# A change to a kernel

A Trainium2 kernel in raw Bass. Each change is traced through the code before it is run; then its result is given, and at the end why.

## The inputs

From the reference program:

~~~python
kernel_name = 'mk_flamingo_gated_d1_seqx_r4_9a58f6'
~~~

The reference program's inputs, by name, type and shape:

~~~text
x: float32 [32, 256, 256]
ctx_1024: float32 [32, 256, 256]
g_xattn: float32 [1]
g_ffn: float32 [1]
L0_xattn_Wq: float32 [256, 256]
L0_xattn_bq: float32 [256]
L0_xattn_Wk: float32 [256, 256]
L0_xattn_bk: float32 [256]
L0_xattn_Wv: float32 [256, 256]
L0_xattn_bv: float32 [256]
L0_xattn_Wo: float32 [256, 256]
L0_xattn_bo: float32 [256]
L0_ffn_router_w: float32 [8, 256]
L0_ffn_wg: float32 [8, 256, 1024]
L0_ffn_wu: float32 [8, 256, 1024]
L0_ffn_wd: float32 [8, 1024, 256]
~~~

## The kernel

This version passes the check below. Parts that the changes do not touch are left out, as marked.

~~~python
from contextlib import ExitStack
import concourse.bass as bass
from concourse import mybir
P = 128
F32 = mybir.dt.float32
F16 = mybir.dt.float16
I32 = mybir.dt.int32
U32 = mybir.dt.uint32
ALU = mybir.AluOpType
ACT = mybir.ActivationFunctionType
AX_X = mybir.AxisListType.X
B, S, D = 32, 256, 256
H, HD = 16, 16
N = B * S
E, F = 8, 1024
K = 2
CAP = int(1.25 * N / E)
T = N // P
TC = S // P
KC = D // P
HM = H // KC
FC = F // P
EPS = 1e-5
QK_SCALE = 16.0
M_SCALE = QK_SCALE * QK_SCALE
SM_SCALE = 1.0 / HD ** 0.5
KROWS = 96
MROW = KROWS
ROW = D + E
SPARE = P
SLOTS = CAP // P
KEPT = 100.0
PRO, TRIPS, NBUF = 6, 8, 3
LAG_B, LAG_C, LAG_D = 1, 2, 4
STEPS = B + LAG_D + 1
T_USES = (0, 0, LAG_D)
P_USES = (0, 0, LAG_D, LAG_B)
M_USES = (LAG_B + 1, LAG_D + 1, LAG_B)
def due(n):
    return not isinstance(n, int) or n > 0
def active(i, lag):
    return not isinstance(i, int) or 0 <= i - lag < B
def uses(i, lags, k):
    if isinstance(i, int):
        return sum(min(max(i - lag, 0), B) for lag in lags) + sum(active(i, lag) for lag in lags[:k])
    return i * len(lags) + (k - sum(lags))
def run(eng, step):
    for i in range(PRO):
        step(i, i % NBUF, i // NBUF)
    with eng.Fori(0, TRIPS) as trip:
        for r in range(NBUF):
            step(trip * NBUF + (PRO + r), r, trip + PRO // NBUF)
    for i in range(PRO + TRIPS * NBUF, STEPS):
        step(i, i % NBUF, i // NBUF)
def lagged(r, turn, lag):
    q = (r - lag) // NBUF
    return (r - lag) % NBUF, turn + q
def wide(ap, n):
    return ap.unsqueeze(1).to_broadcast([ap.shape[0], n, ap.shape[1]])
def attention(nc, dram, wsel, ident, raw):
    x, ctx, out, rows, rsum, rinv = (dram[k] for k in ("x", "ctx", "out", "rows", "rsum", "rinv"))
    NPT = 4
    with ExitStack() as es:
        def sb(name, shape, dt=F32):
            return es.enter_context(nc.sbuf_tensor(name, shape, dt))
        def pb(name):
            return es.enter_context(nc.psum_tensor(name, [P, 512], F32))
        def sem(name):
            return es.enter_context(nc.semaphore(name))
# ... lines 70 to 88 left out
        mhalf = sb("mhalf", [P, TC])
        xt = sb("xt", [P, NBUF, TC, D])
        ct = sb("ct", [P, NBUF, TC, D])
        st1 = sb("st1", [P, TC, 6])
        mv1 = sb("mv1", [P, TC, 2])
# ... lines 94 to 96 left out
        zT = sb("zT", [P, KC, S])
        cT = sb("cT", [P, NBUF, KC, S])
        q32 = sb("q32", [P, KC, S])
        k32 = sb("k32", [P, KC, S])
# ... lines 101 to 103 left out
        kl = sb("kl", [P, KC, S], F16)
        qa = [sb(f"qa{n}", [P, HM, KC, S], F16) for n in range(NBUF)]
        ka = [sb(f"ka{n}", [P, HM, KC, S], F16) for n in range(NBUF)]
        va = sb("va", [P, NBUF, TC, H, 2 * HD])
        mx = sb("mx", [P, TC, H])
        mrow = sb("mrow", [HM, KC, S], F16)
# ... lines 110 to 112 left out
        rec = sb("rec", [P, H * S // P])
        uc = sb("uc", [P, NBUF, KC, S])
        rb = sb("rb", [P, NBUF, KC, S])
        xr = sb("xr", [P, TC, D])
        xb = sb("xb", [P, TC, D])
# ... lines 118 to 147 left out
        waited = sem("waited")
        fixed = [sem(f"fixed{n}") for n in range(NBUF)]
        raw_in0 = sem("raw_in0")
        router_tp = sem("router_tp")
        t_mm, t_out = sem("t_mm"), sem("t_out")
        p_mm, p_out = sem("p_mm"), sem("p_out")
        m_mm, m_out = sem("m_mm"), sem("m_out")
        x_in = [sem(f"x_in{n}") for n in range(NBUF)]
        c_in = [sem(f"c_in{n}") for n in range(NBUF)]
        st1_done = sem("st1_done")
        mv1_done = sem("mv1_done")
        ve1_done = sem("ve1_done")
        rs1_done = sem("rs1_done")
        z_done = sem("z_done")
        qh_done = sem("qh_done")
        kh_done = sem("kh_done")
# ... lines 164 to 186 left out
        mv2_done = sem("mv2_done")
        ve2_done = sem("ve2_done")
        rs2_done = sem("rs2_done")
        z2_done = sem("z2_done")
        top_done = sem("top_done")
        tix_done = sem("tix_done")
        tif_done = sem("tif_done")
        ntop_done = sem("ntop_done")
        ex_done = sem("ex_done")
        dn0_done = sem("dn0_done")
        dn_done = sem("dn_done")
        w1_done = sem("w1_done")
        w2_done = sem("w2_done")
        oh_done = sem("oh_done")
        ow_done = sem("ow_done")
        hit_done = sem("hit_done")
        wt_done = sem("wt_done")
        wsel_done = sem("wsel_done")
        rows_out = sem("rows_out")
        N_CONST = 16 * (3 + H + 1 + 2 * KC + 3)
        POOL_CONSTS = 6
        FIXED = 5
        DVE_CONSTS = 6
        def token_rows(t, b, width):
            return t[bass.ts(b, TC), :, 0:width].rearrange("c p n -> p c n")
        block = es.enter_context(nc.Block())
        def alone(eng):
            eng.sem_inc(waited, 1)
        @block.sync
        def _(sp):
            for dst, src in ((wq_raw, dram["wq"]), (wk_raw, dram["wk"]), (wv_sb, dram["wv"])):
                sp.dma_start(dst[:], src.rearrange("(c p) n -> p c n", p=P)).then_inc(const_in, 16)
            for s in range(H):
                c, g, j = s // 8, (s // 4) % 2, s % 4
                p0 = 32 * j + HD * g
                sp.dma_start(wo_sb[p0:p0 + HD, c, :], dram["wo"][s * HD:(s + 1) * HD, :]).then_inc(const_in, 16)
            sp.dma_start(rt_rows[:], dram["router"]).then_inc(const_in, 16)
            with nc.allow_non_contiguous_dma(reason="256 bias values onto partitions, once"):
                for dst, src in ((bq_raw, dram["bq"]), (bk_raw, dram["bk"])):
                    for a in range(KC):
                        sp.dma_start(dst[:, a:a + 1], src[a * P:(a + 1) * P].rearrange("(m d) -> d m", m=HM)
                                     .unsqueeze(2)).then_inc(const_in, 16)
            for dst, src in ((bv_sb, dram["bv"]), (bo_sb, dram["bo"]), (g_raw, dram["g_xattn"])):
                sp.dma_start(dst[:], src.partition_broadcast(P)).then_inc(const_in, 16)
            sp.dma_start(xt[:, 0, :, :], token_rows(x, 0, D)).then_inc(x_in[0], 16)
            sp.dma_start(ct[:, 0, :, :], token_rows(ctx, 0, D)).then_inc(c_in[0], 16)
            def step(i, r, turn):
                if active(i, -1):
                    if due(i - 1):
                        sp.wait_ge(z_done, i - 1)
                    alone(sp)
                    sp.dma_start(xt[:, (r + 1) % NBUF, :, :], token_rows(x, i + 1, D)).then_inc(x_in[(r + 1) % NBUF], 16)
                    if due(i - 1):
                        sp.wait_ge(t_mm, uses(i - 2, T_USES, 1) + 1)
                    alone(sp)
                    sp.dma_start(ct[:, (r + 1) % NBUF, :, :], token_rows(ctx, i + 1, D)).then_inc(c_in[(r + 1) % NBUF], 16)
                if active(i, LAG_C + 1):
                    b = i - LAG_C - 1
                    rr, _ = lagged(r, turn, LAG_C + 1)
                    sp.wait_ge(u_done, 2 * b + 2)
                    for g in range(2):
                        sp.dma_start(rsum.rearrange("(j a c q) -> a j c q", j=4, a=2, c=KC)[g],
                                     u[HD:P:32, g:4:2, :]).then_inc(den_out, 16)
                    if due(b - 2):
                        sp.wait_ge(an_done, b - 2)
                    for g in range(2):
                        for j in range(4):
                            p0 = 32 * j + HD * g
                            sp.dma_start(uc[p0:p0 + HD, rr, :, :], u[32 * j:32 * j + HD, g:4:2, :]).then_inc(uc_in, 16)
                    sp.wait_ge(den_out, 32 * (b + 1))
                    if due(b):
                        sp.wait_ge(rec_done, b)
                    alone(sp)
                    sp.dma_start(den[:], rsum.rearrange("(p n) -> p n", p=P)).then_inc(den_in, 16)
                if active(i, LAG_B + 1):
                    b = i - LAG_B - 1
                    rr, _ = lagged(r, turn, LAG_B + 1)
                    sp.wait_ge(m_out, uses(i, M_USES, 0) + 1)
                    alone(sp)
                    sp.dma_start(qa[rr][MROW:MROW + 1, :, 1, :], mrow[:, 1, :]).then_inc(m_stack[1], 16)
                if active(i, LAG_D - 1):
                    b = i - LAG_D + 1
                    if due(b):
                        sp.wait_ge(xb_done, b)
                    alone(sp)
                    sp.dma_start(xr[:], token_rows(x, b, D)).then_inc(xr_in, 16)
                if active(i, 0):
                    sp.wait_ge(qh_done, i + 1)
                    alone(sp)
                    if isinstance(i, int) and i < NBUF:
                        sp.wait_ge(fixed[i], FIXED)
                    if due(i - 2):
                        sp.wait_ge(k_sc, H * (i - 2))
                    alone(sp)
                    sp.dma_start(qa[r][0:HD, :, :, :], qh[:]).then_inc(q_stack, 16)
                    sp.dma_start(qa[r][2 * HD:3 * HD, :, :, :], qh[:]).then_inc(q_stack, 16)
                    sp.wait_ge(ql_done, i + 1)
                    alone(sp)
                    sp.dma_start(qa[r][HD:2 * HD, :, :, :], ql[:]).then_inc(q_stack, 16)
                if active(i, 0):
                    sp.wait_ge(kh_done, i + 1)
                    alone(sp)
                    sp.dma_start(ka[r][0:HD, :, :, :], kh[:]).then_inc(k_stack, 16)
                    sp.dma_start(ka[r][HD:2 * HD, :, :, :], kh[:]).then_inc(k_stack, 16)
                    sp.wait_ge(kl_done, i + 1)
                    alone(sp)
                    sp.dma_start(ka[r][2 * HD:3 * HD, :, :, :], kl[:]).then_inc(k_stack, 16)
                if active(i, LAG_D + 1):
                    b = i - LAG_D - 1
                    sp.wait_ge(wt_done, b + 1)
                    alone(sp)
                    sp.dma_start(token_rows(rows, b, ROW), zr[:]).then_inc(rows_out, 16)
                if active(i, LAG_D):
                    b = i - LAG_D
                    sp.wait_ge(x1_done, b + 1)
                    alone(sp)
                    sp.dma_start(token_rows(out, b, D), x1[:]).then_inc(x1_out, 16)
                if active(i, LAG_B):
                    rr, _ = lagged(r, turn, LAG_B)
                    sp.wait_ge(m_out, uses(i, M_USES, 2) + 1)
                    alone(sp)
                    sp.dma_start(qa[rr][MROW:MROW + 1, :, 0, :], mrow[:, 0, :]).then_inc(m_stack[0], 16)
                if active(i, LAG_C + 1):
                    b = i - LAG_C - 1
                    rr, _ = lagged(r, turn, LAG_C + 1)
                    sp.wait_ge(rec_done, b + 1)
                    alone(sp)
                    if due(b):
                        sp.wait_ge(rb_in, 16 * b)
                    alone(sp)
                    sp.dma_start(rinv.rearrange("(p n) -> p n", p=P), rec[:]).then_inc(rec_out, 16)
                    sp.wait_ge(rec_out, 16 * (b + 1))
                    alone(sp)
                    sp.dma_start(rb[:, rr, :, :], rinv.rearrange("(j n) -> j n", j=8).unsqueeze(1)
                                 .to_broadcast([8, HD, KC * S])).then_inc(rb_in, 16)
            run(sp, step)
            for n in range(PREP):
                load_weights(sp, dram, raw, 0, n, raw_in0)
            sp.wait_ge(raw_in0, 48)
            sp.wait_ge(x1_out, 16 * B)
            sp.wait_ge(rows_out, 16 * B)
        @block.gpsimd
        def _(pool):
            nc.gpsimd.memset(ident[:], 0.0).then_inc(const_pool, 1)
            pool.wait_ge(const_pool, 1)
            nc.gpsimd.affine_select(out=ident[:], in_=ident[:], compare_op=ALU.not_equal, fill=1.0, base=0,
                                    pattern=[[-1, P]], channel_multiplier=1).then_inc(const_pool, 1)
            nc.gpsimd.iota(iota_e[:], [[1, E]], base=0, channel_multiplier=0,
                           allow_small_or_imprecise_dtypes=True).then_inc(const_pool, 1)
            nc.gpsimd.memset(eps_sb[:], EPS).then_inc(const_pool, 1)
            nc.gpsimd.memset(mhalf[:], -0.5).then_inc(const_pool, 1)
            nc.gpsimd.memset(va[:, :, :, :, HD:2 * HD], 1.0).then_inc(const_pool, 1)
            pool.wait_ge(const_pool, POOL_CONSTS)
            pool.wait_ge(const_dve, DVE_CONSTS)
            def row_scales(b):
                pool.wait_ge(mv1_done, b + 1)
                if due(b):
                    pool.wait_ge(z_done, b)
                nc.gpsimd.tensor_tensor(ve1[:], mv1[:, :, 1], eps_sb[:], ALU.add).then_inc(ve1_done, 1)
                pool.wait_ge(ve1_done, b + 1)
                nc.gpsimd.tensor_tensor(rs1[:], ve1[:], mhalf[:], ALU.pow).then_inc(rs1_done, 1)
            row_scales(0)
            def fixed_rows(n):
                pool.wait_ge(rs1_done, n + 1)
                count = 0
                for t, row0, row1, value in ((qa[n], 32, 64, 0.0), (ka[n], 32, 64, 0.0), (qa[n], 64, 96, 0.0),
                                             (ka[n], 64, 96, 0.0), (ka[n], MROW, MROW + 1, -M_SCALE)):
                    if count:
                        pool.wait_ge(fixed[n], count)
                    if value:
                        nc.gpsimd.memset(t[row0:row1, :, :, :], value).then_inc(fixed[n], 1)
                    else:
                        nc.gpsimd.memset(t[row0:row1, :, :, :].bitcast(F32), 0.0).then_inc(fixed[n], 1)
                    count += 1
                pool.wait_ge(fixed[n], count)
            def step(i, r, turn):
                if isinstance(i, int) and i < NBUF:
                    fixed_rows(i)
                if active(i, LAG_D):
                    b = i - LAG_D
                    rr, _ = lagged(r, turn, LAG_D)
                    pool.wait_ge(uc_in, 128 * (b + 1))
                    pool.wait_ge(rb_in, 16 * (b + 1))
                    if due(b):
                        pool.wait_ge(p_mm, uses(i - 1, P_USES, 2) + 1)
                    nc.gpsimd.tensor_tensor(an[:], uc[:, rr, :, :], rb[:, rr, :, :], ALU.mult).then_inc(an_done, 1)
                    pool.wait_ge(xr_in, 16 * (b + 1))
                    if due(b):
                        pool.wait_ge(x1_done, b)
                    nc.gpsimd.tensor_tensor(xb[:], xr[:], wide(bo_g[:], TC), ALU.add).then_inc(xb_done, 1)
                if active(i, 0):
                    pool.wait_ge(qh_done, i + 1)
                    if due(i):
                        pool.wait_ge(q_stack, 48 * i)
                    nc.gpsimd.tensor_tensor(ql[:], q32[:], qh[:], ALU.subtract).then_inc(ql_done, 1)
                    pool.wait_ge(kh_done, i + 1)
                    if due(i):
                        pool.wait_ge(k_stack, 48 * i)
                    nc.gpsimd.tensor_tensor(kl[:], k32[:], kh[:], ALU.subtract).then_inc(kl_done, 1)
                if active(i, LAG_D):
                    b = i - LAG_D
                    pool.wait_ge(mv2_done, b + 1)
                    if due(b):
                        pool.wait_ge(z2_done, b)
                    nc.gpsimd.tensor_tensor(ve2[:], mv2[:, :, 1], eps_sb[:], ALU.add).then_inc(ve2_done, 1)
                    pool.wait_ge(ve2_done, b + 1)
                    nc.gpsimd.tensor_tensor(rs2[:], ve2[:], mhalf[:], ALU.pow).then_inc(rs2_done, 1)
                if active(i, -1):
                    row_scales(i + 1)
            run(pool, step)
        @block.tensor
        def _(pe):
            pe.wait_ge(const_pool, POOL_CONSTS)
            pe.wait_ge(const_in, N_CONST)
            for c in range(KC):
                last = nc.tensor.transpose(ps_m[:, c * E:(c + 1) * E], rt_rows[:, c * P:(c + 1) * P], ident[0:E, 0:E])
            last.then_inc(router_tp, 1)
            pe.wait_ge(const_dve, DVE_CONSTS)
            def transposes(src):
                for kc in range(KC):
                    for c in range(TC):
                        last = nc.tensor.transpose(ps_t[:, kc * S + c * P:kc * S + (c + 1) * P],
                                                   src[:, c, kc * P:(kc + 1) * P], ident[:])
                return last
            def step(i, r, turn):
                bB, bC, bD = i - LAG_B, i - LAG_C, i - LAG_D
                rB, _ = lagged(r, turn, LAG_B)
                rC, _ = lagged(r, turn, LAG_C)
                def free(out_sem, lags, k):
                    n = uses(i, lags, k)
                    if due(n):
                        pe.wait_ge(out_sem, n)
                def scores(s):
                    if s == 0:
                        pe.wait_ge(q_stack, 48 * (bB + 1))
                        pe.wait_ge(k_stack, 48 * (bB + 1))
                    n = H * bB + s - 1
                    if due(n):
                        pe.wait_ge(mx_done, n)
                    for c in range(TC):
                        last = nc.tensor.matmul(ps_s[s % 2][:, c * S:(c + 1) * S],
                                                qa[rB][0:KROWS, s % HM, s // HM, c * P:(c + 1) * P],
                                                ka[rB][0:KROWS, s % HM, s // HM, :], start=True, stop=True)
                    last.then_inc(s_mm, 1)
                def key_scores(s):
                    if s % HM == 0:
                        pe.wait_ge(m_stack[s // HM], 16 * (bC + 1))
                    n = H * bC + s - 1
                    if due(n):
                        pe.wait_ge(p_done, n)
                    for c in range(TC):
                        last = nc.tensor.matmul(ps_k[s % 2][:, c * S:(c + 1) * S],
                                                ka[rC][0:KROWS + 1, s % HM, s // HM, c * P:(c + 1) * P],
                                                qa[rC][0:KROWS + 1, s % HM, s // HM, :], start=True, stop=True)
                    last.then_inc(k_sc, 1)
                def p_v(s):
                    pe.wait_ge(p_done, H * bC + s + 1)
                    if s == 0:
                        pe.wait_ge(p_out, uses(i - 1, P_USES, 3) + 1)
                    n = 2 * bC + s // 8
                    if s % 8 == 0 and due(n):
                        pe.wait_ge(u_done, n)
                    j, g = s % 4, (s // 4) % 2
                    for c in range(TC):
                        last = nc.tensor.matmul(ps_v[32 * j:32 * j + 32, g * S:(g + 1) * S],
                                                va[:, rC, c, s, :], pT[:, s % NPT, c, :],
                                                start=(c == 0), stop=(c == TC - 1))
                    last.then_inc(pv_done, 1)
                def max_rows(k, half, b):
                    free(m_out, M_USES, k)
                    pe.wait_ge(mx_done, H * b + HM * (half + 1))
                    for c in range(TC):
                        last = nc.tensor.transpose(ps_m[0:HM, c * P:(c + 1) * P],
                                                   mx[:, c, half * HM:(half + 1) * HM], ident[:])
                    last.then_inc(m_mm, 1)
                for s in range(H + 2):
                    if s < H and active(i, LAG_B):
                        scores(s)
                    if s < H and active(i, LAG_C):
                        key_scores(s)
                    if s == 0 and active(i, 0):
                        pe.wait_ge(z_done, i + 1)
                        free(t_out, T_USES, 0)
                        transposes(z).then_inc(t_mm, 1)
                    if s == 2 and active(i, LAG_B + 1):
                        max_rows(0, 1, bB - 1)
                    if s == 2 and active(i, 0):
                        pe.wait_ge(t_out, uses(i, T_USES, 0) + 1)
                        free(p_out, P_USES, 0)
                        for m in range(KC):
                            for c in range(KC):
                                last = nc.tensor.matmul(ps_p[:, m * S:(m + 1) * S], wq_sb[:, c, m * P:(m + 1) * P], zT[:, c, :],
                                                        start=(c == 0), stop=(c == KC - 1))
                        last.then_inc(p_mm, 1)
                    if s == 2 and active(i, 0):
                        pe.wait_ge(c_in[r], 16 * (turn + 1))
                        free(t_out, T_USES, 1)
                        transposes(ct[:, r]).then_inc(t_mm, 1)
                    if s == 5 and active(i, 0):
                        pe.wait_ge(t_out, uses(i, T_USES, 1) + 1)
                        free(p_out, P_USES, 1)
                        for m in range(KC):
                            for c in range(KC):
                                last = nc.tensor.matmul(ps_p[:, m * S:(m + 1) * S], wk_sb[:, c, m * P:(m + 1) * P], cT[:, r, c, :],
                                                        start=(c == 0), stop=(c == KC - 1))
                        last.then_inc(p_mm, 1)
                    if s == 9 and active(i, LAG_D):
                        pe.wait_ge(an_done, bD + 1)
                        free(p_out, P_USES, 2)
                        for c in range(TC):
                            for kc in range(KC):
                                last = nc.tensor.matmul(ps_p[:, c * D:(c + 1) * D], an[:, kc, c * P:(c + 1) * P],
                                                        wo_sb[:, kc, :], start=(kc == 0), stop=(kc == KC - 1))
                        last.then_inc(p_mm, 1)
                    if s == 10 and active(i, LAG_B):
                        max_rows(2, 0, bB)
                    if s == 14 and active(i, LAG_B):
                        free(p_out, P_USES, 3)
                        for c in range(TC):
                            for kc in range(KC):
                                last = nc.tensor.matmul(ps_p[:, c * D:(c + 1) * D], cT[:, rB, kc, c * P:(c + 1) * P],
                                                        wv_sb[:, kc, :], start=(kc == 0), stop=(kc == KC - 1))
                        last.then_inc(p_mm, 1)
                    if s == 15 and active(i, LAG_D):
                        pe.wait_ge(z2_done, bD + 1)
                        free(t_out, T_USES, 2)
                        transposes(zr).then_inc(t_mm, 1)
                    if s == 4 and active(i, LAG_D + 1):
                        pe.wait_ge(t_out, uses(i - 1, T_USES, 2) + 1)
                        free(m_out, M_USES, 1)
                        for c in range(TC):
                            for kc in range(KC):
                                last = nc.tensor.matmul(ps_m[:, c * E:(c + 1) * E], z2T[:, kc, c * P:(c + 1) * P],
                                                        rt_sb[:, kc, :], start=(kc == 0), stop=(kc == KC - 1))
                        last.then_inc(m_mm, 1)
                    if s >= 2 and active(i, LAG_C):
                        p_v(s - 2)
            run(pe, step)
        @block.scalar
        def _(act):
            act.wait_ge(const_in, N_CONST)
            nc.scalar.activation(g_tanh[:], g_raw[:], ACT.Tanh).then_inc(gate_ready, 1)
            act.wait_ge(const_dve, DVE_CONSTS)
            def step(i, r, turn):
                bB, bC, bD = i - LAG_B, i - LAG_C, i - LAG_D
                def max_out(k, half, b):
                    act.wait_ge(m_mm, uses(i, M_USES, k) + 1)
                    if due(b):
                        act.wait_ge(m_stack[half], 16 * b)
                    nc.scalar.activation(mrow[:, half, :], ps_m[0:HM, 0:S], ACT.Copy,
                                         scale=1.0 / M_SCALE).then_inc(m_out, 1)
                def biased(k, dst, bias, reused):
                    act.wait_ge(p_mm, uses(i, P_USES, k) + 1)
                    if due(i):
                        act.wait_ge(reused, i)
                    for m in range(KC):
                        last = nc.scalar.activation(dst[:, m, :], ps_p[:, m * S:(m + 1) * S], ACT.Identity,
                                                    bias=bias[:, m:m + 1], scale=QK_SCALE)
                    last.then_inc(p_out, 1)
                for s in range(H + 2):
                    if s < H and active(i, LAG_C):
                        act.wait_ge(k_sc, H * bC + s + 1)
                        n = H * bC + s + 1 - NPT
                        if due(n):
                            act.wait_ge(pv_done, n)
                        nc.scalar.activation(pT[:, s % NPT, :, :], ps_k[s % 2][:].rearrange("p (c q) -> p c q", c=TC),
                                             ACT.Exp, scale=SM_SCALE / M_SCALE).then_inc(p_done, 1)
                    if s == 0 and active(i, 0):
                        act.wait_ge(t_mm, uses(i, T_USES, 0) + 1)
                        if due(i):
                            act.wait_ge(p_mm, uses(i - 1, P_USES, 0) + 1)
                        nc.scalar.copy(zT[:], ps_t[:].rearrange("p (c q) -> p c q", c=KC)).then_inc(t_out, 1)
                    if s == 2 and active(i, LAG_B + 1):
                        max_out(0, 1, bB - 1)
                    if s == 3 and active(i, 0):
                        act.wait_ge(t_mm, uses(i, T_USES, 1) + 1)
                        if due(i - 2):
                            act.wait_ge(p_mm, uses(i - 2, P_USES, 3) + 1)
                        nc.scalar.copy(cT[:, r, :, :], ps_t[:].rearrange("p (c q) -> p c q", c=KC)).then_inc(t_out, 1)
                    if s == 3 and active(i, 0):
                        biased(0, q32, bq_sb, ql_done)
                    if s == 6 and active(i, 0):
                        biased(1, k32, bk_sb, kl_done)
                    if s == 11 and active(i, LAG_B):
                        max_out(2, 0, bB)
                    if s in (9, 17) and active(i, LAG_C):
                        half = 0 if s == 9 else 1
                        act.wait_ge(pv_done, H * bC + HM * (half + 1))
                        if half == 0 and due(bC):
                            act.wait_ge(uc_in, 128 * bC)
                            act.wait_ge(den_out, 32 * bC)
                        nc.scalar.copy(u[:, 2 * half:2 * half + 2, :],
                                       ps_v[:].rearrange("p (g q) -> p g q", g=2)).then_inc(u_done, 1)
                    if s == 16 and active(i, LAG_D):
                        act.wait_ge(t_mm, uses(i, T_USES, 2) + 1)
                        if due(bD):
                            act.wait_ge(m_mm, uses(i, M_USES, 1) + 1)
                        nc.scalar.copy(z2T[:], ps_t[:].rearrange("p (c q) -> p c q", c=KC)).then_inc(t_out, 1)
                    if s == 6 and active(i, LAG_D + 1):
                        b = bD - 1
                        act.wait_ge(ntop_done, b + 1)
                        if due(b):
                            act.wait_ge(w2_done, b)
                        for c in range(TC):
                            last = nc.scalar.activation(ex[:, c, :], top[:, c, :], ACT.Exp,
                                                        bias=ntop[:, c:c + 1], accum_out=esum[:, c:c + 1])
                        last.then_inc(ex_done, 1)
            run(act, step)
        @block.vector
        def _(dve):
            dve.wait_ge(const_in, N_CONST)
            dve.wait_ge(const_pool, POOL_CONSTS)
            nc.vector.tensor_scalar(bq_sb[:], bq_raw[:], QK_SCALE, None, ALU.mult).then_inc(const_dve, 1)
            nc.vector.tensor_scalar(bk_sb[:], bk_raw[:], QK_SCALE, None, ALU.mult).then_inc(const_dve, 1)
            for w, raw in ((wq_sb, wq_raw), (wk_sb, wk_raw)):
                for c in range(KC):
                    for half in range(2):
                        last = nc.vector.tensor_copy(
                            w[:, c, half * P:(half + 1) * P].rearrange("p (d m) -> p d m", m=HM),
                            raw[:, c, half * P:(half + 1) * P].rearrange("p (m d) -> p d m", m=HM))
                last.then_inc(const_dve, 1)
            dve.wait_ge(router_tp, 1)
            nc.vector.tensor_copy(rt_sb[:], ps_m[:, 0:KC * E].rearrange("p (c e) -> p c e", c=KC)).then_inc(const_dve, 1)
            dve.wait_ge(gate_ready, 1)
            nc.vector.tensor_scalar(bo_g[:], bo_sb[:], g_tanh[:, 0:1], None, ALU.mult).then_inc(const_dve, 1)
            def row_moments(b, r, turn):
                dve.wait_ge(x_in[r], 16 * (turn + 1))
                for c in range(TC):
                    last = nc.vector.bn_stats(st1[:, c, :], xt[:, r, c, :])
                last.then_inc(st1_done, 1)
                dve.wait_ge(st1_done, b + 1)
                alone(dve)
                for c in range(TC):
                    last = nc.vector.bn_aggr(mv1[:, c, :], st1[:, c, :])
                last.then_inc(mv1_done, 1)
            def normed(b, r):
                dve.wait_ge(rs1_done, b + 1)
                if due(b):
                    dve.wait_ge(t_mm, uses(b - 1, T_USES, 0) + 1)
                for c in range(TC):
                    last = nc.vector.tensor_scalar(z[:, c, :], xt[:, r, c, :], mv1[:, c, 0:1], rs1[:, c:c + 1],
                                                   ALU.subtract, ALU.mult)
                last.then_inc(z_done, 1)
            row_moments(0, 0, 0)
            normed(0, 0)
            def step(i, r, turn):
                bB, bD = i - LAG_B, i - LAG_D
                rB, _ = lagged(r, turn, LAG_B)
                def logits_top(b):
                    logits = ps_m[:, 0:TC * E].rearrange("p (c e) -> p c e", c=TC)
                    dve.wait_ge(m_mm, uses(i, M_USES, 1) + 1)
                    if due(b):
                        dve.wait_ge(ex_done, b)
                    alone(dve)
                    for c in range(TC):
                        last = nc.vector.max(top[:, c, :], logits[:, c, :])
                    last.then_inc(top_done, 1)
                    dve.wait_ge(top_done, b + 1)
                    alone(dve)
                    for c in range(TC):
                        last = nc.vector.max_index(tix[:, c, :], top[:, c, :], logits[:, c, :])
# ... lines 648 to 680 left out
                for s in range(H):
                    if active(i, LAG_B):
                        dve.wait_ge(s_mm, H * bB + s + 1)
                        if s == 0 and due(bB):
                            dve.wait_ge(m_mm, uses(i - 1, M_USES, 2) + 1)
                        if s == HM and due(bB):
                            dve.wait_ge(m_mm, uses(i, M_USES, 0) + 1)
                        nc.vector.tensor_reduce(mx[:, :, s], ps_s[s % 2][:].rearrange("p (c k) -> p c k", c=TC),
                                                AX_X, ALU.max).then_inc(mx_done, 1)
                    if s == 5 and active(i, LAG_D + 1):
                        logits_top(bD - 1)
                    if s == 4 and active(i, 0):
                        dve.wait_ge(p_out, uses(i, P_USES, 0) + 1)
                        if due(i):
                            dve.wait_ge(q_stack, 48 * i)
                        nc.vector.tensor_copy(qh[:], q32[:]).then_inc(qh_done, 1)
                    if s == 7 and active(i, LAG_D + 1):
                        weights(bD - 1)
                    if s == 8 and active(i, 0):
                        dve.wait_ge(p_out, uses(i, P_USES, 1) + 1)
                        if due(i):
                            dve.wait_ge(k_stack, 48 * i)
                        nc.vector.tensor_copy(kh[:], k32[:]).then_inc(kh_done, 1)
                    if s == 9 and active(i, LAG_C + 1):
                        b = i - LAG_C - 1
                        dve.wait_ge(den_in, 16 * (b + 1))
                        if due(b):
                            dve.wait_ge(rec_out, 16 * b)
                        nc.vector.reciprocal(rec[:], den[:]).then_inc(rec_done, 1)
                    if s == 10 and active(i, LAG_D):
                        dve.wait_ge(p_mm, uses(i, P_USES, 2) + 1)
                        dve.wait_ge(xb_done, bD + 1)
                        if due(bD):
                            dve.wait_ge(x1_out, 16 * bD)
                        nc.vector.scalar_tensor_tensor(out=x1[:], in0=ps_p[:].rearrange("p (c n) -> p c n", c=TC),
                                                       scalar=g_tanh[:, 0:1], in1=xb[:], op0=ALU.mult,
                                                       op1=ALU.add).then_inc(p_out, 1)
                    if s == 11 and active(i, LAG_D):
                        dve.wait_ge(p_out, uses(i, P_USES, 2) + 1)
                        for c in range(TC):
                            last = nc.vector.bn_stats(st2[:, c, :], x1[:, c, :])
                        last.then_inc(x1_done, 1)
                        dve.wait_ge(x1_done, bD + 1)
                        alone(dve)
                        for c in range(TC):
                            last = nc.vector.bn_aggr(mv2[:, c, :], st2[:, c, :])
                        last.then_inc(mv2_done, 1)
                    if s == 12 and active(i, -1):
                        row_moments(i + 1, (r + 1) % NBUF, turn + (r + 1) // NBUF)
                    if s == 14 and active(i, -1):
                        normed(i + 1, (r + 1) % NBUF)
                    if s == 13 and active(i, LAG_D):
                        dve.wait_ge(rs2_done, bD + 1)
                        if due(bD):
                            dve.wait_ge(rows_out, 16 * bD)
                        for c in range(TC):
                            last = nc.vector.tensor_scalar(zr[:, c, 0:D], x1[:, c, :], mv2[:, c, 0:1], rs2[:, c:c + 1],
                                                           ALU.subtract, ALU.mult)
                        last.then_inc(z2_done, 1)
                    if s == 15 and active(i, LAG_B):
                        dve.wait_ge(p_mm, uses(i, P_USES, 3) + 1)
                        if due(bB - 2):
                            dve.wait_ge(pv_done, H * (bB - 2))
                        nc.vector.tensor_tensor(va[:, rB, :, :, 0:HD],
                                                ps_p[:].rearrange("p (c h d) -> p c h d", c=TC, h=H),
                                                bv_sb[:].rearrange("p (h d) -> p h d", h=H).unsqueeze(1)
                                                .to_broadcast([P, TC, H, HD]), ALU.add).then_inc(p_out, 1)
            run(dve, step)
Z_SCALE = 16.0
W_SCALE = 64.0
H_SCALE = 16.0
CH = 2
CHUNKS = SLOTS // CH
CS = CH * P
PAIRS = FC // 2
GW = KC * F
WCOLS = 2 * GW + FC * D
PREP = 3
OH = 8
OHG = T // OH
def weight_pieces(n):
    return slice(n * (WCOLS // PREP), (n + 1) * (WCOLS // PREP))
def load_weights(sp, dram, raw, e, n, done):
    sp.dma_start(raw[:, weight_pieces(n)].rearrange("p (c f) -> p c f", c=(KC, KC, FC)[n]),
                 dram[("wg", "wu", "wd")[n]][bass.ds(e, 1)].rearrange("a (c p) f -> p (a c) f", p=P)).then_inc(done, 16)
def experts(nc, dram, wsel, ident, raw):
    out_rows, rows = dram["out_rows"], dram["rows_flat"]
    BITS = range(29, -1, -1)
    with ExitStack() as es:
        def sb(name, shape, dt=F32):
            return es.enter_context(nc.sbuf_tensor(name, shape, dt))
        def pb(name):
            return es.enter_context(nc.psum_tensor(name, [P, 512], F32))
        def sem(name):
            return es.enter_context(nc.semaphore(name))
# ... lines 776 to 794 left out
        before = sb("before", [T, E, T], F16)
# ... lines 796 to 880 left out
        CONSTS = 19
        def alone(eng):
            eng.sem_inc(waited, 1)
        def all_pairs(eng, pair):
            pair(0)
            with eng.Fori(1, E // 2 - 1) as j:
                pair(j)
            pair(E // 2 - 1)
        def later(e):
            return not isinstance(e, int) or e + 1 < E
        block = es.enter_context(nc.Block())
        @block.sync
        def _(sp):
            wflat = dram["wflat"]
            sp.dma_start(wflat.rearrange("(e p t) -> p e t", e=E, p=P), wsel[:]).then_inc(w_out, 16)
            sp.dma_start(g_raw[:], dram["g_ffn"].partition_broadcast(P)).then_inc(g_in, 16)
            sp.wait_ge(w_out, 16)
            sp.dma_start(wall[:], wflat.rearrange("(q n) -> q n", q=P)).then_inc(w_in, 16)
            sp.wait_ge(cp, CONSTS)
            sp.dma_start(out_rows[N:N + SPARE, :], zero[:]).then_inc(zero_out, 16)
            def pair(j):
                for ep in range(2):
                    e = j * 2 + ep
                    for n in range(PREP):
                        if later(e):
                            sp.wait_ge(wh_done, PREP * e + n + 1)
                            alone(sp)
                            sp.wait_ge(wl_done, PREP * e + n + 1)
                            alone(sp)
                            load_weights(sp, dram, raw, e + 1, n, raw_in[n])
            all_pairs(sp, pair)
        @block.gpsimd
        def _(pool):
# ... lines 914 to 943 left out
            def gather(nn, par, e, ep, q):
                if due(nn - 1):
                    pool.wait_ge(z_mm, nn - 1)
                    alone(pool)
                    pool.wait_ge(wsc_done, nn - 1)
                    alone(pool)
                if q == 0:
                    pool.wait_ge(idx_done, e + 1)
                    alone(pool)
                for c in range(CH):
                    t = q * CH + c
# ... lines 955 to 957 left out
            def scatter(nn, par, ep, q):
                pool.wait_ge(y_done, nn + 1)
                alone(pool)
                if q == 0 and ep == 0 and not due(nn):
                    pool.wait_ge(zero_out, 16)
                for c in range(CH):
                    t = q * CH + c
                    if due(nn * 2 + c):
                        pool.wait_ge(added, 32 * nn + 16 * c)
                        alone(pool)
                    nc.gpsimd.indirect_dma_start(
                        out=out_rows, out_offset=bass.IndirectOffsetOnAxis(ap=sidx[ep][:, t:t + 1], axis=0),
# ... lines 970 to 972 left out
            def pair(j):
                for k in range(2 * CHUNKS):
                    ep, q = k // CHUNKS, k % CHUNKS
                    nn, e = j * (2 * CHUNKS) + k, j * 2 + ep
                    if q < CHUNKS - 2:
                        gather(nn + 2, k % 2, e, ep, q + 2)
                    elif later(e):
                        gather(nn + 2, k % 2, e + 1, 1 - ep, q + 2 - CHUNKS)
                    if due(nn):
                        q1 = (q - 1) % CHUNKS
                        scatter(nn - 1, (k - 1) % 2, ep if q else 1 - ep, q1)
# ... lines 984 to 995 left out
            def ranks(mask, k):
                for e in range(E):
                    last = nc.tensor.matmul(ps_u[k][0:T, e:e + 1], mask[:, e, :], ones[:, 0:1], start=True, stop=True)
                last.then_inc(tot_mm, 1)
                pe.wait_ge(bef_done, k + 1)
                nc.tensor.matmul(ps_g[k][:], tri[:], mask[:].rearrange("p e t -> p (e t)"), start=True, stop=False)
                nc.tensor.matmul(ps_g[k][:], ones[0:T, :], before[:].rearrange("p e t -> p (e t)"),
                                 start=False, stop=True).then_inc(rank_mm, 1)
# ... lines 1004 to 1026 left out
            def slots_to_columns(nn, par):
                pe.wait_ge(got_in[par], 32 * (nn // 2 + 1) if isinstance(nn, int) else 16 * (nn - par) + 32)
                if due(nn):
                    pe.wait_ge(zl_done, nn)
                for kc in range(KC):
                    for c in range(CH):
                        last = nc.tensor.transpose(ps_z[:, kc * CS + c * P:kc * CS + (c + 1) * P],
                                                   got[par][:, c, kc * P:(kc + 1) * P], ident[:])
                last.then_inc(z_mm, 1)
# ... lines 1036 to 1049 left out
            def down(nn, par, ep):
                pe.wait_ge(hl_done, PAIRS * (nn + 1))
                if due(nn - 1):
                    pe.wait_ge(y_done, nn - 1)
                for c in range(CH):
                    terms = [(hx, w, f) for f in range(FC)
                             for hx, w in ((hh[par], wh[ep]), (hl[par], wh[ep]), (hh[par], wl[ep]))]
                    for k, (hx, w, f) in enumerate(terms):
                        a = 2 * GW + f * D
                        last = nc.tensor.matmul(ps_y[par][:, c * D:(c + 1) * D], hx[:, f, c * P:(c + 1) * P],
                                                w[:, a:a + D], start=(k == 0), stop=(k == len(terms) - 1))
                last.then_inc(y_mm, 1)
# ... lines 1062 to 1084 left out
        def _(act):
            act.wait_ge(g_in, 16)
            nc.scalar.activation(g_tanh[:], g_raw[:], ACT.Tanh).then_inc(g_t, 1)
            def split_high(e, ep, n):
                if due(e):
                    act.wait_ge(raw_in[n], 16 * e)
                if n == 0 and due(e - 1):
                    act.wait_ge(y_mm, CHUNKS * (e - 1))
                nc.scalar.activation(wh[ep][:, weight_pieces(n)], raw[:, weight_pieces(n)], ACT.Copy,
                                     scale=W_SCALE).then_inc(wh_done, 1)
            def tokens_high(nn, par):
                act.wait_ge(z_mm, nn + 1)
                if due(nn - 1):
                    act.wait_ge(gu_mm, PAIRS * (nn - 1))
                nc.scalar.activation(zh[par][:], ps_z[:].rearrange("p (c q) -> p c q", c=KC), ACT.Copy,
                                     scale=Z_SCALE).then_inc(zh_done, 1)
            for n in range(PREP):
                split_high(0, 0, n)
            tokens_high(0, 0)
            def hidden_high(nn, par, m):
                act.wait_ge(hs_done, PAIRS * nn + m + 1)
                if m == 0 and due(nn - 1):
                    act.wait_ge(y_mm, nn - 1)
                nc.scalar.copy(hh[par][:, 2 * m:2 * m + 2, :], hs[m % 2][:]).then_inc(hh_done, 1)
            def pair(j):
                for k in range(2 * CHUNKS):
                    ep, q, par = k // CHUNKS, k % CHUNKS, k % 2
                    nn, e = j * (2 * CHUNKS) + k, j * 2 + ep
                    for m in range(PAIRS):
                        act.wait_ge(gu_mm, PAIRS * nn + m + 1)
                        n = PAIRS * nn + m - 1
                        if due(n):
                            act.wait_ge(hs_done, n)
                        nc.scalar.activation(sg[m % 2][:], ps_g[m % 2][:].rearrange("p (c q) -> p c q", c=2), ACT.Silu,
                                             scale=1.0 / (Z_SCALE * W_SCALE)).then_inc(sg_done, 1)
                        if m:
                            hidden_high(nn, par, m - 1)
                        if m == PAIRS - 1:
                            hidden_high(nn, par, m)
                        if m == 1 and (q < CHUNKS - 1 or later(e)):
                            tokens_high(nn + 1, 1 - par)
                        if m == 2 and q < PREP and later(e):
                            split_high(e + 1, 1 - ep, q)
            all_pairs(act, pair)
# ... lines 1129 to 1133 left out
            def split_low(e, ep, n, width=None, part_=0):
                dve.wait_ge(wh_done, PREP * e + n + 1)
                cols = weight_pieces(n)
                nc.vector.scalar_tensor_tensor(out=wl[ep][:, cols], in0=raw[:, cols], scalar=W_SCALE, in1=wh[ep][:, cols],
                                               op0=ALU.mult, op1=ALU.subtract).then_inc(wl_done, 1)
# ... lines 1139 to 1162 left out
            def tiles_before(k):
                dve.wait_ge(tot_mm, k + 1)
                nc.vector.tensor_tensor(before[:], ps_u[k][0:T, 0:E].unsqueeze(2).to_broadcast([T, E, T]),
                                        tmask[:].unsqueeze(1).to_broadcast([T, E, T]), ALU.mult).then_inc(bef_done, 1)
# ... lines 1167 to 1191 left out
            def slot_rhs(e, ep):
                if due(e):
                    dve.wait_ge(hot_used, OHG * e)
                nc.vector.tensor_copy(pe_x[:], pin[:, bass.ds(e, 1), :].rearrange("p a t -> p (a t)"))
                nc.vector.tensor_copy(je_x[:], jin[:, bass.ds(e, 1), :].rearrange("p a t -> p (a t)")).then_inc(rhs_step, 1)
                dve.wait_ge(rhs_step, 2 * e + 1)
                nc.vector.tensor_tensor(hits[:], je_x[:].unsqueeze(2).to_broadcast([P, T, SLOTS]),
                                        slot_j[:].unsqueeze(1).to_broadcast([P, T, SLOTS]), ALU.is_equal).then_inc(rhs_step, 1)
                dve.wait_ge(rhs_step, 2 * e + 2)
                nc.vector.tensor_tensor(rhs[ep][:, :, 0:SLOTS], hits[:], tok_t[:].unsqueeze(2).to_broadcast([P, T, SLOTS]),
                                        ALU.mult)
                nc.vector.tensor_scalar(rhs[ep][:, :, SLOTS:], hits[:], part[:, 0:1], None, ALU.mult).then_inc(rhs_done, 1)
            def hot_group(e, g):
                n = OHG * e + g - 1
                if due(n):
                    dve.wait_ge(hot_used, n)
                nc.vector.tensor_tensor(hot[g % 2][:], slot_p[:].unsqueeze(1).to_broadcast([P, OH, P]),
                                        pe_x[:, g * OH:(g + 1) * OH].unsqueeze(2).to_broadcast([P, OH, P]),
                                        ALU.is_equal).then_inc(hot_done, 1)
# ... lines 1211 to 1229 left out
            def tokens_low(nn, par):
                dve.wait_ge(zh_done, nn + 1)
                nc.vector.scalar_tensor_tensor(out=zl[par][:], in0=ps_z[:].rearrange("p (c q) -> p c q", c=KC),
                                               scalar=Z_SCALE, in1=zh[par][:], op0=ALU.mult,
                                               op1=ALU.subtract).then_inc(zl_done, 1)
            def slot_weights(nn, par, e):
                if due(nn - 1):
                    dve.wait_ge(y_done, nn - 1)
                nc.vector.tensor_scalar(wsc[par][:], got[par][:, :, bass.ds(e + D, 1)], g_out[:, 0:1], None,
                                        ALU.mult).then_inc(wsc_done, 1)
            tokens_low(0, 0)
            slot_weights(0, 0, 0)
            def hidden_low(nn, par, m):
                dve.wait_ge(hh_done, PAIRS * nn + m + 1)
                nc.vector.tensor_tensor(hl[par][:, 2 * m:2 * m + 2, :], hs[m % 2][:], hh[par][:, 2 * m:2 * m + 2, :],
                                        ALU.subtract).then_inc(hl_done, 1)
            def weigh(nn, par):
                dve.wait_ge(y_mm, nn + 1)
                if due(nn - 1):
                    dve.wait_ge(added, 32 * (nn - 1))
                for c in range(CH):
                    last = nc.vector.tensor_scalar(y[par][:, c, :], ps_y[par][:, c * D:(c + 1) * D], wsc[par][:, c, :],
                                                   None, ALU.mult)
                last.then_inc(y_done, 1)
# ... lines 1254 to 1288 left out
def block_program(nc, x, ctx, g_xattn, g_ffn, wq, bq, wk, bk, wv, bv, wo, bo, router, wg, wu, wd, out):
# ... lines 1290 to 1295 left out
    dram["rows_flat"] = nc.dram_tensor("rows", [N, ROW], F32).ap()
    dram["rows"] = dram["rows_flat"].rearrange("(t p) n -> t p n", p=P)
    dram["rsum"] = nc.dram_tensor("rsum", [H * S], F32).ap()
    dram["rinv"] = nc.dram_tensor("rinv", [H * S], F32).ap()
    dram["wflat"] = nc.dram_tensor("wflat", [E * P * T], F32).ap()
    with ExitStack() as es:
        wsel = es.enter_context(nc.sbuf_tensor("wsel", [P, E, T], F32))
        ident = es.enter_context(nc.sbuf_tensor("ident", [P, P], F32))
        raw = es.enter_context(nc.sbuf_tensor("raw", [P, WCOLS], F32))
        attention(nc, dram, wsel, ident, raw)
        experts(nc, dram, wsel, ident, raw)
_INS = ["x", "ctx_1024", "g_xattn", "g_ffn", "L0_xattn_Wq", "L0_xattn_bq", "L0_xattn_Wk", "L0_xattn_bk",
        "L0_xattn_Wv", "L0_xattn_bv", "L0_xattn_Wo", "L0_xattn_bo", "L0_ffn_router_w", "L0_ffn_wg",
        "L0_ffn_wu", "L0_ffn_wd"]
def kernel(**inputs):
# ... lines 1311 to 1315 left out
    for name in _INS:
        a = np.ascontiguousarray(inputs[name])
        arrays[f"in_{name}"] = a
        args.append(nc.dram_tensor(f"in_{name}", a.shape, mybir.dt.from_np(a.dtype), kind="ExternalInput").ap())
    args.append(nc.dram_tensor("out_rows", (N + SPARE, D), F32, kind="ExternalOutput").ap())
# ... lines 1321 to 1324 left out
~~~

## The check

Each version is built for the chip and then run in the instruction-level simulator with its race detector on. The run must end, and the outputs must be finite and agree with the reference within bounds. A version can fail by a data race, a semaphore race, a deadlock, NaN or inf, wrong values, a read of memory that it has not written, or a refusal by the build. The simulator fills memory that was never written with NaN and refuses most reads of bytes that still belong to an earlier tile.

## Change 1, to the kernel above

~~~diff
--- before.py
+++ after.py
@@ -228,14 +228,16 @@
                                      .unsqueeze(2)).then_inc(const_in, 16)
             for dst, src in ((bv_sb, dram["bv"]), (bo_sb, dram["bo"]), (g_raw, dram["g_xattn"])):
                 sp.dma_start(dst[:], src.partition_broadcast(P)).then_inc(const_in, 16)
-            sp.dma_start(xt[:, 0, :, :], token_rows(x, 0, D)).then_inc(x_in[0], 16)
+            for n in range(2):
+                sp.dma_start(xt[:, n, :, :], token_rows(x, n, D)).then_inc(x_in[n], 16)
             sp.dma_start(ct[:, 0, :, :], token_rows(ctx, 0, D)).then_inc(c_in[0], 16)
             def step(i, r, turn):
+                if active(i, -2):
+                    if due(i):
+                        sp.wait_ge(z_done, i)
+                    alone(sp)
+                    sp.dma_start(xt[:, (r + 2) % NBUF, :, :], token_rows(x, i + 2, D)).then_inc(x_in[(r + 2) % NBUF], 16)
                 if active(i, -1):
-                    if due(i - 1):
-                        sp.wait_ge(z_done, i - 1)
-                    alone(sp)
-                    sp.dma_start(xt[:, (r + 1) % NBUF, :, :], token_rows(x, i + 1, D)).then_inc(x_in[(r + 1) % NBUF], 16)
                     if due(i - 1):
                         sp.wait_ge(t_mm, uses(i - 2, T_USES, 1) + 1)
                     alone(sp)
@@ -360,6 +362,8 @@
                     count += 1
                 pool.wait_ge(fixed[n], count)
             def step(i, r, turn):
+                if active(i, -1):
+                    row_scales(i + 1)
                 if isinstance(i, int) and i < NBUF:
                     fixed_rows(i)
                 if active(i, LAG_D):
@@ -391,8 +395,6 @@
                     nc.gpsimd.tensor_tensor(ve2[:], mv2[:, :, 1], eps_sb[:], ALU.add).then_inc(ve2_done, 1)
                     pool.wait_ge(ve2_done, b + 1)
                     nc.gpsimd.tensor_tensor(rs2[:], ve2[:], mhalf[:], ALU.pow).then_inc(rs2_done, 1)
-                if active(i, -1):
-                    row_scales(i + 1)
             run(pool, step)
         @block.tensor
         def _(pe):
@@ -725,9 +727,9 @@
                         for c in range(TC):
                             last = nc.vector.bn_aggr(mv2[:, c, :], st2[:, c, :])
                         last.then_inc(mv2_done, 1)
-                    if s == 12 and active(i, -1):
+                    if s == 1 and active(i, -1):
                         row_moments(i + 1, (r + 1) % NBUF, turn + (r + 1) // NBUF)
-                    if s == 14 and active(i, -1):
+                    if s == 3 and active(i, -1):
                         normed(i + 1, (r + 1) % NBUF)
                     if s == 13 and active(i, LAG_D):
                         dve.wait_ge(rs2_done, bD + 1)
~~~

### Trace

1. The hunks in order.
- Sync prologue: loads `xt` slots 0 and 1, raising `x_in[0]` and `x_in[1]`.
- Sync `step`: the `xt` load is now batch i+2 into slot `(r + 2) % NBUF`, under `active(i, -2)`, behind `z_done >= i`. The `ct` load is unchanged.
- GpSimd `step`: `row_scales(i + 1)` moves from the end to the top, ahead of `fixed_rows(i)`. It touches `mv1`, `ve1`, `rs1`, `mv1_done`, `z_done`, `ve1_done`, `rs1_done`.
- VectorE `step`: `row_moments(i + 1)` moves from s=12 to s=1 and `normed(i + 1)` from s=14 to s=3. They touch `xt`, `st1`, `mv1`, `rs1`, `z`, `x_in`, `t_mm`.
No shape or allocation changes.

2. Range and counts of the `xt` load. PRO=6, TRIPS·NBUF=24, so the loop covers i=6..29 and the tail i=30..36. In the loop `active` is always true: i=29 loads batch 31, which is in range. At i=30, 30+2=32 fails `active`. Batch b lands in slot b%3: step 0 puts batch 2 in slot 2, step 1 batch 3 in slot 0, step 29 (r=2) batch 31 in slot 1. `row_moments` waits `x_in[r] >= 16 * (turn + 1)`, which is 16·(b//3+1): batch 1 needs 16 (prologue), batch 3 needs 32, batch 31 needs 176, the eleventh load of slot 1. The counts agree.

3. Does the new load overwrite a slot still being read? Step i overwrites batch i−1. `normed(i − 1)` raises `z_done` to i, and `sp.wait_ge(z_done, i)` covers it. The `bn_stats` reads finished earlier: `normed` waits `rs1_done`, which follows `mv1_done`, which follows `st1_done`. The same chain puts the wait on `x_in` for batch i−1 ahead of the next increment of that semaphore, so one DMA per semaphore is in flight. Step 0 has no wait and slot 2 is fresh. Closed.

4. `st1`, `mv1`, `ve1`, `rs1`. `bn_aggr` for b writes `mv1`, read before by `row_scales(b − 1)` and `normed(b − 1)`. GpSimd's read precedes `rs1_done = b`, which VectorE awaited in `normed(b − 1)`. GpSimd writes `ve1` and `rs1` for b behind `pool.wait_ge(z_done, b)`, which covers `normed(b − 1)` reading `rs1` and, through `rs1_done`, the previous `pow` reading `ve1`. These lines are as before.

5. Same-engine neighbours. `normed(b − 1)` reads `mv1` at s=3 of one step and `bn_aggr` rewrites it at s=1 of the next. Is its completion known by then? At s=0 of step i≥1 VectorE waits `s_mm >= H*(i−1)+1`, and at s=1 for +2. TensorE issues `scores(1)` after `pe.wait_ge(z_done, i + 1)` at its s=0, so the wait at s=1 carries the completion of `normed(i)`. Step 0 has no scores: `normed(0, 0)` in the prologue reads `mv1`, then `row_moments(1)` follows at once. It waits `x_in[1] >= 16` and then `st1_done >= 2`, raised by a later VectorE instruction than `normed(0)`. The Trainium skill, page "PSUM — Partial Sum Buffer", states that the VectorE queue is strict FIFO, so `bn_aggr` behind that wait comes after `normed(0)`. For `st1`, `bn_aggr(0)` completed before `rs1_done = 1`, awaited in `normed(0)`. Closed.

6. `z`. `normed(i + 1)` waits `t_mm >= uses(i, T_USES, 0) + 1`, the transpose of `z` at TensorE s=0 of step i. Values: i=0 gives 1, i=1 gives 3, i=6 gives 6+6+2+1=15, and the loop form 3·6−4+1=15 matches. The write is ordered after the read. The danger is a cycle, since the wait now sits at s=3.

7. TensorE's path to that transpose in step i. `scores(0)` needs `q_stack`, `k_stack >= 48·i` (sync step i−1) and `mx_done >= 16(i−1)−1` (VectorE step i−1). `key_scores(0)` needs `m_stack[0] >= 16(i−1)` (sync step i−1) and `p_done` from ScalarE step i−1. `z_done >= i+1` comes from VectorE step i−1. `free(t_out, T_USES, 0)` needs ScalarE's `z2T` copy of step i−1. None needs VectorE step i beyond s=3. VectorE at s=3 first waits `s_mm` for `scores(3)`, which lies behind TensorE s=2: `max_rows(0, 1)` needs `mx_done` of step i−1, and `free(p_out, P_USES, 0)` needs the `va` write at s=15 of step i−1. No cycle here.

8. The GpSimd move. `row_scales(i + 1)` at the top of step i waits `mv1_done >= i+2`, raised at VectorE s=1 of step i. Does VectorE reach s=1 without GpSimd step i? It needs `scores(0)` and `scores(1)`: `q_stack`, `k_stack` depend on `ql_done`, `kl_done >= i`, from GpSimd step i−1. It needs `x_in` for batch i+1, issued first in sync step i−1. In the other direction VectorE s=3 needs `rs1_done >= i+2`, so GpSimd must finish step i−1: `an` and `xb` need sync step i−2, `qh_done`, `kh_done` and `mv2_done` come from VectorE step i−1 at s=4, 8 and 11. All are earlier than VectorE step i.

9. Work now queued behind `row_scales`: `an_done` feeds TensorE s=9, `xb_done` VectorE s=10, `ql_done >= i+1` the sync step i. All consumers are later than VectorE s=1. Sync step i waits `an_done >= i−5` and `xb_done >= i−3`; the latter is b+1 for b=i−4, GpSimd step i. That wait precedes `q_stack` of step i, needed only in step i+1. The earlier sync items feed `den_in` (VectorE s=9) and `m_stack[1]` (TensorE s=8). GpSimd's `an` in step i needs `uc_in`, `rb_in` from sync step i−1, which ends on `rec_done` from VectorE s=9 of step i−1. The chain resolves.

10. `fixed_rows(n)` waits `rs1_done >= n+1`. With `row_scales(n + 1)` ahead the count reaches n+2 and the wait passes. Step 0: GpSimd runs `row_scales(0)`, VectorE `normed(0)` and `row_moments(1)`, GpSimd `row_scales(1)` with `z_done >= 1`, then the memsets. Sync waits `fixed[0] >= 5` before the `qa` DMAs, and the `ka` DMAs follow on that queue. TensorE's prologue wait `const_dve >= 6` is met before `row_moments(0)`.

11. Increments against waits. `rs1_done` rises to i+2 only after `z_done >= i+1`, thus after VectorE's wait for i+1. `mv1_done`, `z_done`, `st1_done` each have one incrementing engine. Sync's wait `z_done >= i` is met by a single producer's i-th increment.

12. Tail. Step 30 runs batch 31 on VectorE and GpSimd (30+1<32); step 31 runs none. `z_done` ends at 32, as TensorE step 31 needs.

13. The VectorE lines 648 to 680 (`logits_top`, `weights`) are left out; they run at s=5 and s=7, after both moved calls.

14. No fault is found on the printed lines. The riskiest new accesses are the `mv1` rewrite at step 0 directly behind `normed(0, 0)`, closed by `dve.wait_ge(st1_done, b + 1)`, and the two-ahead `xt` load, closed by `sp.wait_ge(z_done, i)`. No wait cycle appears in steps 7 to 10. The version is expected to pass.

Verdict before the run: it passes the check (chance of passing: 85 in 100).

### Result

The version failed with a data race.

~~~text
RaceCondition: Serialization hazard (Pool instruction with Q7 core 2 writing SBUF partitions 32-47 then Pool instruction with Q7 core 0 writing SBUF partitions 32-47): the earlier instruction is Pool instruction #15 and engine Pool is only synchronized with Pool instructions through #14 when the current instruction issues; two Q7 cores both reading, or both writing, the same 16 SBUF partitions at the same time can corrupt data and hang the Pool engine (seen on trn2 hardware). Make the Pool engine wait for the earlier instruction's completion before it issues the current one.
Earlier instruction:
I-901 :  PL TensorTensor wait:S[ve1_done]>=2 out=[dt.float32@rs1_set:[[2, 128], [1, 2]]] in=[dt.float32@ve1_set:[[2, 128], [1, 2]], dt.float32@mhalf_set:[[2, 128], [1, 2]]] op=AluOpType.pow  update:S[rs1_done]++1
Current instruction:
I-903 :  PL Memset wait:S[rs1_done]>=1 out=[dt.float32@qa0_set+65536:[[2048, 32], [1, 2048]]] mode=Const constant=0  update:S[fixed0]++1
~~~

## Trying a fix

The earlier instruction is the `pow` of `row_scales(1)`: it waits `ve1_done` >= 2, writes `rs1` from partition 0, so Q7 core 2 serves partitions 32-47. The current one is the first memset of `fixed_rows(0)`, which starts `qa[0]` at partition 32, so core 0 serves them. In step 0 the change puts `row_scales(i + 1)` ahead of `fixed_rows(i)`. The wait `rs1_done` >= n + 1 = 1 is then met by `row_scales(0)`, while the second `pow`, Pool instruction #15, may still run; Pool is known complete only through #14. Steps 1 and 2 repeat the slip. The moved `row_scales` call set it off. A repair can make the wait cover the latest `pow`: n + 2. Raising the count keeps the early `row_scales`. The other printed Pool compute instructions in `step` start at partition 0, and `fixed_rows` ends with its own wait.

~~~diff
--- before.py
+++ after.py
@@ -350,5 +350,5 @@
             row_scales(0)
             def fixed_rows(n):
-                pool.wait_ge(rs1_done, n + 1)
+                pool.wait_ge(rs1_done, n + 2)
                 count = 0
                 for t, row0, row1, value in ((qa[n], 32, 64, 0.0), (ka[n], 32, 64, 0.0), (qa[n], 64, 96, 0.0),
~~~

Before `fixed_rows(n)`, `row_scales(0)` to `row_scales(n + 1)` have been issued, so `rs1_done` reaches exactly n + 2 for n = 0, 1, 2 and the wait names the last Pool instruction. It adds no cycle, because that instruction precedes it on the same engine and `active(i, -1)` holds in these steps. The remaining risk is a second fault from the moved VectorE calls or the two-ahead `xt` load that the early stop hid; their counts and orders appear sound. Chance of passing: 88 in 100.

The patched version passed the check.

The pass confirms that the raised count closes the reported race and that no second fault showed in the check; no chip ran this version. The patch cures the fault: the first memset now starts after the newest `pow` has completed, which gives up only the overlap of those two instructions in steps 0 to 2. The early `row_scales`, the moved VectorE calls and the two-ahead `xt` load all stay. The printed code shows no other place to mend.

## Why change 1 failed

The deciding rule comes from the message: two Q7 cores must not both read, or both write, the same 16 partitions at once, even in different tensors. The Trainium skill, page "GPSIMD Engine Reference", says that consecutive Pool instructions are no barrier between cores. Before the change `n + 1` named the instruction issued just before the first memset. The message reports corruption and hangs seen on trn2; no chip run of this version is shown.

The trace in hindsight. Step 10 went wrong: "With `row_scales(n + 1)` ahead the count reaches n+2 and the wait passes." It tested the wait only for deadlock and assumed that a wait that passes is harmless. It never asked what the wait ordered.

The printed code showed the purpose. The memsets in `fixed_rows` neither read nor write `rs1`, so the wait carried no data. Each later memset waits `fixed[n] >= count`, and the function ends on `pool.wait_ge(fixed[n], count)`, although the targets share no bytes. These waits serialise instructions on partial partition ranges against their GpSimd neighbours.

Step 8 examined the move only for wait cycles. Step 14 therefore ranked the `mv1` and `xt` accesses as riskiest and missed this pair; the patched version passed with both left as the change made them. The counts in steps 2, 6, 9 and 12 recount correctly.

To carry over. When a call that increments a semaphore is moved ahead of a wait on it in the same engine's stream, recompute which increment the wait's value now names, since a wait that an older increment meets does not cover the newer instruction. On GpSimd, check this for two instructions whose operands start at different partitions and share some partitions, in either order, even when the tensors differ.
